# A change to a kernel

A Trainium2 kernel in raw Bass for eight cores. Each change is traced through the code before it is run; then its result is given, and at the end why.

## The inputs

From the reference program:

~~~python
kernel_name = 'mk_sandwich_d1_jaxref_1024_dc8a4d'
def setup_inputs(seed: int = 0):
    np.random.seed(seed)
    _w = jnp.asarray
    def _L0_attn_setup():
        import jax, jax.numpy as jnp
        import numpy as np
        D_MODEL = 1024
        N_HEAD = 16
        SEQ = 2048
        BATCH = 2
        key = jax.random.key(seed)
        x = jax.random.normal(key, (BATCH, SEQ, D_MODEL), dtype=jnp.float32)
        return {'x': x}
    _L0_attn_in = _L0_attn_setup()
    def _L0_ffn_setup():
        import jax, jax.numpy as jnp
        import numpy as np
        def _binarize(w):
            alpha = jax.lax.stop_gradient(jnp.mean(jnp.abs(w), axis=1, keepdims=True))
            bw = alpha * jnp.sign(w)
            return w + jax.lax.stop_gradient(bw - w)
        key = jax.random.key(seed)
        k1, k2, k3, k4, k5 = jax.random.split(key, 5)
        D, H = (1024, 4096)
        x = jax.random.normal(k1, (64, 196, D), dtype=jnp.float32)
        w1 = jax.random.normal(k2, (H, D), dtype=jnp.float32) * 0.02
        b1 = jax.random.normal(k3, (H,), dtype=jnp.float32) * 0.02
        w2 = jax.random.normal(k4, (D, H), dtype=jnp.float32) * 0.02
        b2 = jax.random.normal(k5, (D,), dtype=jnp.float32) * 0.02
        return {'x': x, 'w1': w1, 'b1': b1, 'w2': w2, 'b2': b2}
    _L0_ffn_in = _L0_ffn_setup()
    _d = {
        "L0_attn_x": _L0_attn_in["x"],
        "L0_ffn_w1": _L0_ffn_in["w1"],
        "L0_ffn_b1": _L0_ffn_in["b1"],
        "L0_ffn_w2": _L0_ffn_in["w2"],
        "L0_ffn_b2": _L0_ffn_in["b2"],
    }
    _x0 = _d["L0_attn_x"]
    _d["L0_attn_x"] = jax.random.normal(jax.random.fold_in(jax.random.key(seed), 1), (8, 4096, 1024), dtype=_x0.dtype)
    del _x0
    return _d
~~~

## The kernel

This version passes the check below.

~~~python
import numpy as np
import concourse.bass as bass
import concourse.mybir as mybir
from concourse import bass_utils as _bass_utils
from concourse.bass_utils import run_bass_kernel_spmd
if not getattr(_bass_utils, "_ldw_patch", False):
    _orig_run_command = _bass_utils.run_command
    def _run_command_ldw(argv, **kwargs):
        try:
            argv = ["--enable-ldw-opt=true" if a == "--enable-ldw-opt=false"
                    else a for a in argv]
        except TypeError:
            pass
        return _orig_run_command(argv, **kwargs)
    _bass_utils.run_command = _run_command_ldw
    _bass_utils._ldw_patch = True
F32 = mybir.dt.float32
BF16 = mybir.dt.bfloat16
SIGN = mybir.dt.float8e4
U8 = mybir.dt.uint8
AF = mybir.ActivationFunctionType
ALU = mybir.AluOpType
AX = mybir.AxisListType
P = 128
D = 1024
H = 16
HD = 64
HFF = 4096
EPS = 1e-5
S = 4096
NW = S // 512
KCN = S // 128
NP = H // 2
VW = 130
SHIFT = 56.0
NB = 4
NX = 4
STAGE = (20, 20, 22, 22, 24, 24, 26, 60)
LOAD_AT, LOAD, AHEAD, GATE = 12.0, 2.8, 9.0, 2.2
def plan():
    steps, first = [], []
    for w in range(NW):
        first.append(len(steps))
        for p in range(NP):
            for kc in range(4 * (w + 1)):
                steps.append((w, p, kc, max(0, P * (kc - 4 * w))))
    NS = len(steps)
    first.append(NS)
    order = []
    pe, act, dve, pool = 0.0, 0.0, 0.0, 0.0
    table = "exp"
    tiles = [("ln1", n) for n in range(8)]
    for w in range(NW):
        tiles += [("st", 4 * w + t) for t in range(4)]
        if w + 2 < NW:
            tiles += [("ln1", 4 * (w + 2) + t) for t in range(4)]
    stage_of = {t: 0 for t in tiles}
    ready = {t: 0.0 for t in tiles}
    loaded = {t: 7.0 + 3.0 * i for i, t in enumerate(tiles[:4])}
    xn_free = [0.0] * 4
    normed = [None] * NW
    t2_done = [None] * NW
    t1_done = [None] * NW
    steps_done = {}
    exp_done, mask_done, masks, sc_at = {}, {}, [], 0
    signed, turned, sign_done = 0, 0, {}
    w1_done, w2_done = None, None
    raw2_done = 0.0
    banks, uses, held = [0.0, 0.0], [0, 0], None
    piece = 0
    evac, gelu_done, gelu_next, half_done = {}, {}, 0, 0.0
    lnq, acc = [], {}
    def vector(at, cost):
        nonlocal dve
        dve = max(dve, at) + cost - 0.08
        return dve
    def power(at):
        nonlocal pool
        pool = max(pool, at) + 0.8
        return pool + 0.1
    def bank():
        return sum(uses) % 2 if held is None else 1 - held
    def spot(s):
        return s < NS and steps[s][2] >= 4 * steps[s][0] - 1
    def try_tiles():
        nonlocal pe, xn_free
        open_ = [i for i, t in enumerate(tiles) if stage_of[t] < 4][:4]
        for i in open_:
            t = tiles[i]
            kind, n = t
            w = n // 4
            st = stage_of[t]
            if i >= 4 and t not in loaded:
                if tiles[i - 4] not in steps_done:
                    break
                loaded[t] = steps_done[tiles[i - 4]] + (12.0 if pe < 150 else 6.0)
            if kind == "ln1":
                if w >= 2 and sc_at < first[w - 1] + (first[w] - first[w - 1]) * (n % 4 + 1) // 6:
                    continue
            elif normed[w] is None:
                continue
            if ready[t] > pe + 0.1:
                continue
            if st == 0:
                at = loaded[t] if kind == "ln1" else normed[w] + 0.1
                if at > pe + 0.1 or dve > pe + 0.5 or (w >= 2 and spot(sc_at)):
                    continue
                order.append(("ln1s", n) if kind == "ln1" else ("ystat", w, n % 4))
                ready[t] = power(vector(at, 1.75) + 0.1)
                stage_of[t] = 1
                return True
            if st == 1 and kind == "st":
                if loaded[t] > pe or dve > pe + 0.5 or (w >= 2 and spot(sc_at)):
                    continue
                order.append(("x1", w, n % 4))
                ready[t] = power(vector(ready[t], 3.1) + 0.1)
                stage_of[t] = 2
                return True
            if st in (1, 2):
                if i >= 8 and (stage_of[tiles[i - 4]] < 4 or xn_free[i % 4] > pe) or dve > pe + 0.5:
                    continue
                order.append(("ln1a", n) if kind == "ln1" else ("xn2", w, n % 4))
                ready[t] = vector(ready[t], 0.82) + 0.2
                stage_of[t] = 3
                return True
            b = bank()
            if banks[b] > pe or (i and stage_of[tiles[i - 1]] < 4):
                continue
            if kind == "st" and w >= 2 and piece < 128 * (w - 2) + 64:
                continue
            if kind == "st" and w == 1 and turned < 64:
                continue
            order.append(("t1", n) if kind == "ln1" else ("t2", w, n % 4))
            pe = max(pe, ready[t]) + 0.55
            uses[b] += 1
            banks[b] = vector(pe + 0.2, 0.7) + 0.1
            stage_of[t] = 4
            steps_done[t] = pe + 1.0
            xn_free[i % 4] = pe if kind == "st" else 1e9
            if kind == "ln1" and n % 4 == 3:
                xn_free = [pe + 8.0] * 4
            if n % 4 == 3:
                (t1_done if kind == "ln1" else t2_done)[w] = banks[b]
            return True
        return False
    def try_prep():
        nonlocal pe, act, dve, signed, turned, w1_done, w2_done
        if turned < signed:
            i = turned
            b = bank()
            if sign_done[i] <= pe and banks[b] <= pe:
                order.append(("w1b", i) if i < 32 else ("w2t", (i - 32) // 4, (i - 32) % 4))
                pe += 0.55
                uses[b] += 1
                banks[b] = vector(pe + 0.2, 0.7) + 0.1
                turned += 1
                if i == 31:
                    w1_done = pe + 1.0
                if i == 63:
                    w2_done = pe + 1.0
                return True
        i = signed
        if i < 64:
            if (turned >= i - 3 and LOAD_AT + LOAD * (i + 1) <= pe and act <= pe + GATE
                    and (i % 2 or dve <= pe + 1.2)):
                order.append(("w1a", i) if i < 32 else ("w2a", (i - 32) // 4, i % 4))
                act = max(act, pe) + (1.95 if i % 2 else 0.92)
                sign_done[i] = act + 0.1
                if i % 2 == 0:
                    sign_done[i] = max(sign_done[i], vector(pe, 1.21) + 0.1)
                signed += 1
                return True
        return False
    def kept(s):
        if s < 0:
            return True
        w, p, kc, c0 = steps[s]
        return w == 0 or kc < 4 * w + 3 or all(stage_of[("st", 4 * w - 4 + t)] >= 2 for t in range(4))
    def late(s):
        total = 0
        for w in range(NW - 1):
            a = first[w + 1] + STAGE[w]
            b = first[w + 2] + STAGE[w + 1]
            total += 128 * min(max(s - a, 0), b - a) // (b - a)
        return total
    def try_piece():
        nonlocal pe, piece, held, gelu_next
        if piece >= 128 * NW:
            return False
        w, i = piece // 128, piece % 128
        if i < 64:
            hc, half = i // 2, i % 2
            if half == 0:
                if t2_done[w] is None or t2_done[w] > pe or w1_done is None or w1_done > pe:
                    return False
                if w and hc < 8 and acc.get((w - 1, hc // 2), 1e9) > pe + 1.0:
                    return False
                b = bank()
                if banks[b] > pe:
                    return False
                if hc >= 8 and gelu_done.get((w, (hc - 8) // 4), 1e9) > pe + 1.0:
                    return False
                held = b
                uses[b] += 1
            order.append(("f1", w, hc, half))
            pe += 0.864
            if half:
                b, held = held, None
                banks[b] = vector(pe + 0.2, 0.81) + 0.1
                evac[(w, hc)] = banks[b]
        else:
            u, j = (i - 64) // 8, i % 8
            if gelu_done.get((w, j), 1e9) > pe:
                return False
            if j == 0:
                b = bank()
                if banks[b] > pe or w2_done is None:
                    return False
                held = b
                uses[b] += 1
            order.append(("f2", w, u // 2, u % 2, j))
            pe += 0.864
            if j == 7:
                b, held = held, None
                banks[b] = vector(pe + 0.2, 0.7) + 0.1
                vector(banks[b], 0.7)
                if u % 2:
                    lnq.append([0, w, u // 2, banks[b] + 0.6])
        piece += 1
        return True
    def try_gelu():
        nonlocal act, table, gelu_next
        w, b = gelu_next // 4, gelu_next % 4
        if w >= NW or evac.get((w, 8 * b + 7), 1e9) > pe + 0.2 or (w == 0 and w2_done is None and b >= 2):
            return False
        order.append(("gelu", w, b))
        act = max(act, pe) + (1.3 if table == "exp" else 0.0)
        table = "gelu"
        for i in range(2):
            act += 1.9
            gelu_done[(w, 2 * b + i)] = act + 0.1
        gelu_next += 1
        return True
    def try_last():
        if not lnq or lnq[0][3] > pe + 0.2 or dve > pe + 0.5:
            return False
        st, w, t, at = lnq[0]
        if st == 0:
            order.append(("ln3", w, t))
            lnq[0] = [1, w, t, power(vector(at, 1.75) + 0.1)]
        else:
            order.append(("fin", w, t))
            acc[(w, t)] = vector(at, 1.1) + 7.0
            lnq.pop(0)
        return True
    def put_mask(force):
        if masks and (force or exp_done[masks[0]] < pe + 0.3):
            s = masks.pop(0)
            order.append(("mask", s))
            mask_done[s] = vector(exp_done[s] + 0.1, 0.3) + 0.1
            return True
        return False
    av_at, norm_done = 0, 0.0
    def value(s, more=False):
        nonlocal pe, norm_done
        w, p, kc, c0 = steps[s]
        while s in masks:
            put_mask(True)
        order.append(("av", s))
        pe = max(pe, exp_done[s] + 0.1, mask_done.get(s, 0.0))
        if kc == 0:
            pe = max(pe, norm_done)
        pe += 0.03 * 2 * (4 - c0 // P) + (0.0 if more else 0.1)
        if kc == 4 * w + 3:
            order.append(("norm", w, p))
            norm_done = vector(pe + 0.2, 0.95) + 0.1
            if p == NP - 1:
                normed[w] = norm_done
    def step(s, more=False):
        nonlocal pe, act, table
        w, p, kc, c0 = steps[s]
        if s >= 2:
            pe = max(pe, exp_done[s - 2] + 0.1)
        order.append(("sc", s))
        pe += 0.216 * (512 - c0) / 512 + (0.0 if more else 0.1)
        act = max(act, pe + 0.25) + (1.3 if table != "exp" else 0.0)
        table = "exp"
        act += 0.1 + 0.82 * (512 - c0) / 512
        exp_done[s] = act
        if kc >= 4 * w:
            masks.append(s)
    while sc_at < NS or av_at < NS or piece < 128 * NW or lnq or try_last():
        while try_gelu() or put_mask(False):
            pass
        if try_last():
            continue
        if try_tiles() or try_prep():
            continue
        s = sc_at
        behind = piece < late(s)
        can = (s < NS and t1_done[steps[s][0]] is not None and t1_done[steps[s][0]] + 0.1 <= pe
               and (s < 2 or exp_done[s - 2] <= pe + 0.1) and kept(s - 2)
               and (s < first[1] or w2_done is not None or act <= pe + AHEAD))
        if behind and try_piece():
            continue
        if can:
            step(s)
            sc_at += 1
            two = (s >= 2 and s + 1 < NS and exp_done[s - 1] <= pe + 0.2 and kept(s - 1)
                   and t1_done[steps[s + 1][0]] is not None and t1_done[steps[s + 1][0]] + 0.1 <= pe)
            if two:
                step(s + 1, True)
                sc_at += 1
            if s >= 2:
                value(s - 2)
                av_at = s - 1
            if two:
                value(s - 1, True)
                av_at = s
            continue
        if s == NS and av_at < NS and exp_done[av_at] <= pe + 0.1:
            value(av_at)
            av_at += 1
            continue
        if try_piece():
            continue
        pe += 0.05
    return steps, order, tiles
def build_program():
    nc = bass.Bass("TRN2", target_bir_lowering=False)
    x_in = nc.dram_tensor("x_in", [KCN, P, D], F32, kind="ExternalInput").ap()
    w1_in = nc.dram_tensor("w1_in", [32, P, D], F32, kind="ExternalInput").ap()
    b1_in = nc.dram_tensor("b1_in", [P, 32], F32, kind="ExternalInput").ap()
    w2_in = nc.dram_tensor("w2_in", [8, P, HFF], F32, kind="ExternalInput").ap()
    b2_in = nc.dram_tensor("b2_in", [1, D], F32, kind="ExternalInput").ap()
    out_t = nc.dram_tensor("out", [KCN, P, D], F32, kind="ExternalOutput").ap()
    scr_a = nc.dram_tensor("scr_a", [1, D], F32, kind="Internal").ap()
    scr_k = nc.dram_tensor("scr_k", [NP, P, S], BF16, kind="Internal").ap()
    scr_v = nc.dram_tensor("scr_v", [NP, P, KCN, VW], BF16, kind="Internal").ap()
    def sb(name, shape, dtype):
        return nc.alloc_sbuf_tensor(name, shape, dtype).ap()
    ident = sb("ident", [P, P], BF16)
    tril01 = sb("tril01", [P, P], BF16)
    b2b = sb("b2b", [P, D], F32)
    stat = sb("stat", [P, 232], F32)
    taken = [0]
    def col(n):
        taken[0] += n
        return stat[:, taken[0] - n:taken[0]]
    mhalf, alpha1, b1_sb, a2p, alpha2, nby = col(1), col(32), col(32), col(32), col(8), col(KCN)
    bn = col(12)
    mv1, ve1, rs1 = [col(2) for _ in range(4)], [col(1) for _ in range(4)], [col(1) for _ in range(4)]
    mvy, vey, rsy = [col(2) for _ in range(4)], [col(1) for _ in range(4)], [col(1) for _ in range(4)]
    mv2, ve2, rs2 = [col(2) for _ in range(4)], [col(1) for _ in range(4)], [col(1) for _ in range(4)]
    mv3, ve3, rs3 = [col(2) for _ in range(4)], [col(1) for _ in range(4)], [col(1) for _ in range(4)]
    nb3 = [col(1) for _ in range(4)]
    rden = col(8).rearrange("p (h q) -> p h q", h=2)
    w1r = sb("w1r", [P, 32, 8, P], SIGN)
    w2r = sb("w2r", [P, 32, D], SIGN)
    al2b = sb("al2b", [P, D], F32)
    kt = [sb(f"kt{i}", [P, 512], BF16) for i in range(NB)]
    vt = [sb(f"vt{i}", [P, 4, VW], BF16) for i in range(NB)]
    kq = [sb(f"kq{i}", [P, NP, 512], BF16) for i in range(2)]
    PT = [sb(f"PT{i}", [P, 2, 512], BF16) for i in range(3)]
    xn2f = [sb(f"xn2f{i}", [P, 8, 512], BF16) for i in range(2)]
    y_win = sb("y_win", [P, 4, D], F32)
    xr = [sb(f"xr{i}", [P, D], F32) for i in range(NX)]
    xn = sb("xn", [P, NP, 4, VW], BF16)
    gh = nc.alloc_sbuf_tensor("gh", [P, 49152], U8)
    gbase = nc.lookup_mloc(gh).addr
    def at(name, shape, dtype, off):
        return nc.alloc_sbuf_tensor_at(name, shape, dtype, offset=gbase + off).ap()
    g = at("g", [P, 32, 512], BF16, 0)
    hst = at("hst", [P, 8, 512], F32, 32768)
    o2 = [at(f"o2_{t}", [P, D], F32, 32768 + 4096 * t) for t in range(4)]
    sw = [xn2f[1][:, 2 * i:2 * i + 2, :].rearrange("p a q -> p (a q)") for i in range(4)]
    w2raw = [at(f"w2raw{i}", [P, D], F32, 16384 + 4096 * i) for i in range(4)]
    v0 = at("v0", [P, NP, 4, VW], BF16, 0)
    w1raw = [at(f"w1raw{i}", [P, D], F32, 32768 + 4096 * i) for i in range(4)]
    ps_s = [nc.alloc_psum_tensor(f"ps_s{i}", [P, 2, 512], F32).ap() for i in range(2)]
    ps_av = nc.alloc_psum_tensor("ps_av", [P, 2, 512], F32).ap()
    ps_f = [nc.alloc_psum_tensor(f"ps_f{i}", [P, 512], F32).ap() for i in range(2)]
    ps_fb = [ps_f[i].bitcast(BF16) for i in range(2)]
    av_sum = bass.AP(ps_av.tensor, 0, [[1024, P], [512 + HD, 2], [66, 4]])
    av_val = bass.AP(ps_av.tensor, 1, [[1024, P], [512 - 1, 2], [66, 4], [1, HD]])
    steps, order, tiles = plan()
    TILE = {t: i for i, t in enumerate(tiles)}
    NS = len(steps)
    PLACE = {ev: i for i, ev in enumerate(order)}
    USE, uses, held = {}, [0, 0], None
    for ev in order:
        if (ev[0] in ("t1", "t2", "w1b", "w2t") or (ev[0] == "f1" and ev[3] == 0)
                or (ev[0] == "f2" and ev[4] == 0)):
            b = sum(uses) % 2 if held is None else 1 - held
            USE[ev] = (b, uses[b])
            uses[b] += 1
            if ev[0] in ("f1", "f2"):
                held = b
        elif (ev[0] == "f1" and ev[3] == 1) or (ev[0] == "f2" and ev[4] == 7):
            held = None
    def drained(eng, *events):
        for b in range(2):
            last = max([USE[ev][1] + 1 for ev in events if USE[ev][0] == b], default=0)
            if last:
                eng.wait_ge(s_free[b], last)
    VN, KN, VLAST, KLAST = {}, {}, {}, {}
    vlist, klist = [], []
    for w in range(1, NW):
        for p in range(NP):
            for c in range(w + 1):
                VN[(w, p, c)] = len(vlist)
                vlist.append((w, p, c))
                if c < w:
                    KN[(w, p, c)] = len(klist)
                    klist.append((w, p, c))
    for s, (w, p, kc, c0) in enumerate(steps):
        if w:
            VLAST[VN[(w, p, kc // 4)]] = s
        if kc < 4 * w:
            KLAST[KN[(w, p, kc // 4)]] = s
    PAIR_END = {(w, p): s for s, (w, p, kc, c0) in enumerate(steps) if kc == 4 * w + 3}
    MASKN, n = {}, 0
    for ev in order:
        if ev[0] == "mask":
            n += 1
            MASKN[ev[1]] = n
    sem = nc.alloc_semaphore
    s_cst = sem("s_cst")
    s_b1 = sem("s_b1")
    s_b2 = sem("s_b2")
    s_dv = sem("s_dv")
    s_sc = sem("s_sc")
    s_exp = sem("s_exp")
    s_mask = sem("s_mask")
    s_av = sem("s_av")
    s_norm = sem("s_norm")
    s_full = [sem(f"s_full{i}") for i in range(2)]
    s_free = [sem(f"s_free{i}") for i in range(2)]
    s_v = [sem(f"s_v{i}") for i in range(NB)]
    s_k = [sem(f"s_k{i}") for i in range(NB)]
    s_xr = [sem(f"s_xr{i}") for i in range(NX)]
    s_vwin0 = sem("s_vwin0")
    s_ve1 = sem("s_ve1")
    s_rs1 = sem("s_rs1")
    s_xn = sem("s_xn")
    s_vst = sem("s_vst")
    s_kst = sem("s_kst")
    s_vey = sem("s_vey")
    s_rsy = sem("s_rsy")
    s_x1 = sem("s_x1")
    s_x1st = [sem(f"s_x1st{t}") for t in range(4)]
    s_ve2 = sem("s_ve2")
    s_rs2 = sem("s_rs2")
    s_xn2 = sem("s_xn2")
    s_gel = sem("s_gel")
    s_ve3 = sem("s_ve3")
    s_rs3 = sem("s_rs3")
    s_fin = sem("s_fin")
    s_acc = [sem(f"s_acc{t}") for t in range(4)]
    s_w1d = [sem(f"s_w1d{i}") for i in range(4)]
    s_w1s = sem("s_w1s")
    s_w1r = sem("s_w1r")
    s_w2d = [sem(f"s_w2d{i}") for i in range(4)]
    s_w2s = sem("s_w2s")
    s_w2r = sem("s_w2r")
    s_w1a = sem("s_w1a")
    s_w2a = sem("s_w2a")
    s_al2 = sem("s_al2")
    s_al2st = sem("s_al2st")
    s_al2b = sem("s_al2b")
    with nc.Block() as block:
        @block.tensor
        def pe_program(pe):
            pe.wait_ge(s_cst, 7)
            for ev in order:
                name = ev[0]
                if name == "sc":
                    s = ev[1]
                    w, p, kc, c0 = steps[s]
                    pair = NP * w + p
                    if kc == 0 and p == 0:
                        drained(pe, *[("t1", 4 * w + t) for t in range(4)])
                    query = kq[w % 2][:, p, :]
                    if kc < 4 * w:
                        n = KN[(w, p, kc // 4)]
                        if kc % 4 == 0:
                            pe.wait_ge(s_k[n % NB], 16 * (n // NB + 1))
                        keys = kt[n % NB]
                    else:
                        keys = query
                    for h in range(2):
                        mm = pe.matmul(ps_s[s % 2][:, h, c0:512],
                                       keys[64 * h:64 * h + 64, P * (kc % 4):P * (kc % 4 + 1)],
                                       query[64 * h:64 * h + 64, c0:512],
                                       start=True, stop=True)
                        if h == 0 and s >= 2:
                            mm._wait_ge(s_exp, s - 1)
                    mm.then_inc(s_sc, 1)
                elif name == "av":
                    s = ev[1]
                    w, p, kc, c0 = steps[s]
                    pair = NP * w + p
                    if w == 0:
                        values = v0[:, p, kc, :]
                    else:
                        n = VN[(w, p, kc // 4)]
                        values = vt[n % NB][:, kc % 4, :]
                        if kc % 4 == 0:
                            pe.wait_ge(s_v[n % NB], 16 * (n // NB + 1))
                    if kc == 0 and pair >= 1:
                        pe.wait_ge(s_norm, pair)
                    if kc >= 4 * w:
                        pe.wait_ge(s_mask, MASKN[s])
                    first = True
                    for h in range(2):
                        for qb in range(c0 // P, 4):
                            mm = pe.matmul(ps_av[:, h, 66 * qb:66 * qb + 65],
                                           PT[s % 3][:, h, P * qb:P * (qb + 1)],
                                           values[:, 65 * h:65 * h + 65],
                                           start=(kc == 0 and qb == 0), stop=(kc == 4 * w + qb),
                                           skip_group_check=True)
                            if first:
                                mm._wait_ge(s_exp, s + 1)
                                first = False
                    mm.then_inc(s_av, 1)
                elif name == "t1":
                    tc = ev[1]
                    b, u = USE[ev]
                    pe.wait_ge(s_xn, tc + 1)
                    rows = (v0 if tc < 4 else xn)[:, :, tc % 4, :]
                    for a in range(NP):
                        tr = pe.transpose(ps_fb[b][:, P * a:P * (a + 1)], rows[:, a, 1:P + 1], ident)
                        if a == 0 and u:
                            tr._wait_ge(s_free[b], u)
                    tr.then_inc(s_full[b], 1)
                elif name == "t2":
                    w, t = ev[1:]
                    b, u = USE[ev]
                    n = 4 * w + t
                    pe.wait_ge(s_xn2, n + 1)
                    for a in range(8):
                        tr = pe.transpose(ps_fb[b][:, P * a:P * (a + 1)],
                                          xn[:, a, t, 1:P + 1], ident)
                        if a == 0 and u:
                            tr._wait_ge(s_free[b], u)
                    tr.then_inc(s_full[b], 1)
                elif name == "f1":
                    w, hc, half = ev[1:]
                    b, u = USE[("f1", w, hc, 0)]
                    if half == 0:
                        if hc == 0:
                            drained(pe, *[("t2", w, t) for t in range(4)])
                        if w == 0:
                            drained(pe, ("w1b", hc))
                    for c in range(4 * half, 4 * half + 4):
                        mm = pe.matmul(ps_f[b], w1r[:, hc, c, :],
                                       xn2f[w % 2][:, c, :], start=(c == 0), stop=(c == 7))
                        if c == 0 and u:
                            mm._wait_ge(s_free[b], u)
                    if half:
                        mm.then_inc(s_full[b], 1)
                elif name == "f2":
                    w, t, dh, j = ev[1:]
                    b, u = USE[("f2", w, t, dh, 0)]
                    if t == 0 and dh == 0:
                        pe.wait_ge(s_gel, 8 * w + j + 1)
                        if w == 0 and j == 0:
                            drained(pe, *[("w2t", dc, i) for dc in range(8) for i in range(4)])
                    for k in range(4 * j, 4 * j + 4):
                        mm = pe.matmul(ps_f[b], g[:, k, P * t:P * (t + 1)],
                                       w2r[:, k, 512 * dh:512 * (dh + 1)],
                                       start=(k == 0), stop=(k == 31))
                        if k == 0 and u:
                            mm._wait_ge(s_free[b], u)
                    if j == 7:
                        mm.then_inc(s_full[b], 1)
                elif name == "w1b":
                    hc = ev[1]
                    b, u = USE[ev]
                    pe.wait_ge(s_w1s, hc + 1)
                    for a in range(8):
                        tr = pe.transpose(ps_fb[b][:, P * a:P * (a + 1)],
                                          sw[hc % 4][:, P * a:P * (a + 1)], ident)
                        if a == 0 and u:
                            tr._wait_ge(s_free[b], u)
                    tr.then_inc(s_full[b], 1)
                elif name == "w2t":
                    dc, i = ev[1:]
                    b, u = USE[ev]
                    pe.wait_ge(s_w2s, 4 * dc + i + 1)
                    for a in range(8):
                        tr = pe.transpose(ps_fb[b][:, P * a:P * (a + 1)],
                                          sw[i][:, P * a:P * (a + 1)], ident)
                        if a == 0 and u:
                            tr._wait_ge(s_free[b], u)
                    tr.then_inc(s_full[b], 1)
        @block.scalar
        def act_program(act):
            for ev in order:
                name = ev[0]
                if name == "sc":
                    s = ev[1]
                    c0 = steps[s][3]
                    exp = act.activation(PT[s % 3][:, :, c0:512], ps_s[s % 2][:, :, c0:512], AF.Exp,
                                         bias=-SHIFT, scale=0.125).then_inc(s_exp, 1)
                    if s >= 3 and PLACE[("av", s - 3)] > PLACE[ev]:
                        exp._wait_ge(s_av, s - 2)
                    else:
                        exp._wait_ge(s_sc, s + 1)
                elif name == "gelu":
                    w, b = ev[1:]
                    if w == 0 and b == 0:
                        act.wait_ge(s_vwin0, 16)
                    if w == 0 and b == 2:
                        drained(act, *[("w2t", 7, i) for i in range(4)])
                        act.wait_ge(s_w2r, 16)
                    drained(act, *[("f1", w, 8 * b + i, 0) for i in range(8)])
                    for i in range(2):
                        act.activation(g[:, 8 * b + 4 * i:8 * b + 4 * i + 4, :].rearrange("p a q -> p (a q)"),
                                       hst[:, 4 * i:4 * i + 4, :].rearrange("p a q -> p (a q)"),
                                       AF.Gelu).then_inc(s_gel, 1)
                elif name == "w1a":
                    hc = ev[1]
                    if hc >= 4:
                        b, u = USE[("w1b", hc - 4)]
                        act.wait_ge(s_full[b], u + 1)
                    act.wait_ge(s_w1d[hc % 4], 16 * (hc // 4 + 1))
                    if hc % 2:
                        act.activation(sw[hc % 4], w1raw[hc % 4], AF.Abs,
                                       accum_out=alpha1[:, hc:hc + 1]).then_inc(s_w1a, 1)
                        act.wait_ge(s_w1a, hc // 2 + 1)
                    act.activation(sw[hc % 4], w1raw[hc % 4], AF.Sign).then_inc(s_w1s, 1)
                elif name == "w2a":
                    dc, q = ev[1:]
                    n = 4 * dc + q
                    b, u = USE[("w2t", dc - 1, q) if dc else ("w1b", 28 + q)]
                    act.wait_ge(s_full[b], u + 1)
                    act.wait_ge(s_w2d[n % 4], 16 * (n // 4 + 1))
                    if n % 2:
                        act.activation(sw[q], w2raw[n % 4], AF.Abs,
                                       accum_out=a2p[:, n:n + 1]).then_inc(s_w2a, 1)
                        act.wait_ge(s_w2a, n // 2 + 1)
                    act.activation(sw[q], w2raw[n % 4], AF.Sign).then_inc(s_w2s, 1)
        @block.vector
        def dve_program(dve):
            own, O2_DONE = [0], {}
            def mark(inst):
                own[0] += 1
                inst.then_inc(s_dv, 1)
                return own[0]
            def mean_and_variance(src, mv, ve, s_out):
                for hf in range(2):
                    k = mark(dve.bn_stats(bn[:, 6 * hf:6 * hf + 6], src[:, 512 * hf:512 * (hf + 1)]))
                k = mark(dve.bn_aggr(mv, bn)._wait_ge(s_dv, k))
                dve.tensor_scalar_add(ve, mv[:, 1:2], EPS)._wait_ge(s_dv, k).then_inc(s_out, 1)
            def x_is_loaded(i):
                dve.wait_ge(s_xr[i % NX], 16 * (i // NX + 1))
            def xn_is_free(i):
                if i >= 8:
                    kind, n = tiles[i - 4]
                    if kind == "ln1":
                        dve.wait_ge(s_vst, 16 * (n // 4))
                    b, u = USE[("t1", n) if kind == "ln1" else ("t2", n // 4, n % 4)]
                    dve.wait_ge(s_full[b], u + 1)
            for ev in order:
                name = ev[0]
                if name == "mask":
                    s = ev[1]
                    c0 = steps[s][3]
                    blk = PT[s % 3][:, :, c0:c0 + P]
                    dve.tensor_mul(blk, blk, tril01.unsqueeze(1).to_broadcast([P, 2, P])
                                   )._wait_ge(s_exp, s + 1).then_inc(s_mask, 1)
                elif name == "norm":
                    w, p = ev[1:]
                    k = mark(dve.reciprocal(rden, av_sum
                                            )._wait_ge(s_av, PAIR_END[(w, p)] + 1))
                    dve.tensor_mul(y_win[:, :, P * p:P * (p + 1)].rearrange("p q (h c) -> p h q c", h=2),
                                   av_val,
                                   rden.unsqueeze(3).to_broadcast([P, 2, 4, HD])
                                   )._wait_ge(s_dv, k).then_inc(s_norm, 1)
                elif name == "ln1s":
                    tc = ev[1]
                    i = TILE[("ln1", tc)]
                    x_is_loaded(i)
                    mean_and_variance(xr[i % NX], mv1[tc % 4], ve1[tc % 4], s_ve1)
                elif name == "ln1a":
                    tc = ev[1]
                    i = TILE[("ln1", tc)]
                    xn_is_free(i)
                    rows = (v0 if tc < 4 else xn)[:, :, tc % 4, :]
                    dve.tensor_scalar(out=rows[:, :, 1:P + 1],
                                      in0=xr[i % NX].rearrange("p (a c) -> p a c", c=P),
                                      scalar1=mv1[tc % 4][:, 0:1], scalar2=rs1[tc % 4],
                                      op0=ALU.subtract, op1=ALU.mult
                                      )._wait_ge(s_rs1, tc + 1).then_inc(s_xn, 1)
                elif name == "t1":
                    tc = ev[1]
                    b, u = USE[ev]
                    w = tc // 4
                    if tc % 4 == 0 and w >= 2:
                        dve.wait_ge(s_kst, 16 * (w - 1))
                        dve.wait_ge(s_sc, PAIR_END[(w - 2, NP - 1)] + 1)
                    dve.tensor_copy(kq[w % 2][:, :, P * (tc % 4):P * (tc % 4 + 1)],
                                    ps_fb[b].rearrange("p (a q) -> p a q", q=P)
                                    )._wait_ge(s_full[b], u + 1).then_inc(s_free[b], 1)
                elif name == "ystat":
                    w, t = ev[1:]
                    n = 4 * w + t
                    if t == 0:
                        dve.wait_ge(s_norm, NP * (w + 1))
                    mean_and_variance(y_win[:, t, :], mvy[t], vey[t], s_vey)
                elif name == "x1":
                    w, t = ev[1:]
                    n = 4 * w + t
                    i = TILE[("st", n)]
                    x_is_loaded(i)
                    dve.scalar_tensor_tensor(out=nby[:, n:n + 1], in0=mvy[t][:, 0:1], scalar=-1.0,
                                             in1=rsy[t], op0=ALU.mult, op1=ALU.mult
                                             )._wait_ge(s_rsy, n + 1)
                    dve.scalar_tensor_tensor(out=xr[i % NX], in0=y_win[:, t, :], scalar=rsy[t],
                                             in1=xr[i % NX], op0=ALU.mult, op1=ALU.add
                                             ).then_inc(s_x1, 1)
                    dve.wait_ge(s_x1, n + 1)
                    mean_and_variance(xr[i % NX], mv2[t], ve2[t], s_ve2)
                elif name == "xn2":
                    w, t = ev[1:]
                    n = 4 * w + t
                    i = TILE[("st", n)]
                    xn_is_free(i)
                    dve.tensor_scalar(out=xn[:, :, t, 1:P + 1],
                                      in0=xr[i % NX].rearrange("p (a c) -> p a c", c=P),
                                      scalar1=mv2[t][:, 0:1], scalar2=rs2[t],
                                      op0=ALU.subtract, op1=ALU.mult
                                      )._wait_ge(s_rs2, n + 1).then_inc(s_xn2, 1)
                elif name == "t2":
                    w, t = ev[1:]
                    b, u = USE[ev]
                    dve.tensor_copy(xn2f[w % 2][:, :, P * t:P * (t + 1)],
                                    ps_fb[b].rearrange("p (a q) -> p a q", q=P)
                                    )._wait_ge(s_full[b], u + 1).then_inc(s_free[b], 1)
                elif name == "f1" and ev[3] == 1:
                    w, hc = ev[1], ev[2]
                    b, u = USE[("f1", w, hc, 0)]
                    if hc >= 8 and hc % 4 == 0:
                        dve.wait_ge(s_gel, 8 * w + (hc - 8) // 4 + 1)
                    if hc == 0 and w == 0:
                        dve.wait_ge(s_b1, 16)
                        dve.wait_ge(s_w1s, 32)
                        dve.wait_ge(s_w1a, 16)
                        dve.wait_ge(s_w1r, 16)
                        k = mark(dve.tensor_scalar_mul(alpha1, alpha1, 1.0 / D))
                        dve.wait_ge(s_dv, k)
                    if hc < 8 and hc % 2 == 0 and w:
                        dve.wait_ge(s_acc[hc // 2], 16 * w)
                    dve.tensor_scalar(out=hst[:, hc % 8, :], in0=ps_f[b],
                                      scalar1=alpha1[:, hc:hc + 1], scalar2=b1_sb[:, hc:hc + 1],
                                      op0=ALU.mult, op1=ALU.add
                                      )._wait_ge(s_full[b], u + 1).then_inc(s_free[b], 1)
                elif name == "f2" and ev[4] == 7:
                    w, t, dh = ev[1:4]
                    b, u = USE[("f2", w, t, dh, 0)]
                    if w == 0 and t == 0 and dh == 0:
                        dve.wait_ge(s_b2, 16)
                        dve.wait_ge(s_al2b, 16)
                    half = o2[t][:, 512 * dh:512 * (dh + 1)]
                    dve.tensor_mul(half, ps_f[b], al2b[:, 512 * dh:512 * (dh + 1)]
                                   )._wait_ge(s_full[b], u + 1).then_inc(s_free[b], 1)
                    O2_DONE[(w, t, dh)] = mark(
                        dve.tensor_add(half, half, b2b[:, 512 * dh:512 * (dh + 1)])._wait_ge(s_free[b], u + 1))
                elif name == "ln3":
                    w, t = ev[1:]
                    dve.wait_ge(s_dv, O2_DONE[(w, t, 1)])
                    mean_and_variance(o2[t], mv3[t], ve3[t], s_ve3)
                elif name == "fin":
                    w, t = ev[1:]
                    n = 4 * w + t
                    k = mark(dve.scalar_tensor_tensor(out=nb3[t], in0=mv3[t][:, 0:1], scalar=rs3[t],
                                                      in1=nby[:, n:n + 1], op0=ALU.mult,
                                                      op1=ALU.subtract)._wait_ge(s_rs3, n + 1))
                    dve.tensor_scalar(out=o2[t], in0=o2[t], scalar1=rs3[t], scalar2=nb3[t],
                                      op0=ALU.mult, op1=ALU.subtract
                                      )._wait_ge(s_dv, k).then_inc(s_fin, 1)
                elif name == "w1b":
                    hc = ev[1]
                    b, u = USE[ev]
                    dve.tensor_copy(w1r[:, hc, :, :].rearrange("p c q -> p (c q)"), ps_fb[b], saturate=False
                                    )._wait_ge(s_full[b], u + 1).then_inc(s_free[b], 1)
                elif name == "w1a" and ev[1] % 2 == 0:
                    hc = ev[1]
                    dve.tensor_reduce(alpha1[:, hc:hc + 1], w1raw[hc % 4], axis=AX.X, op=ALU.add,
                                      apply_absolute_value=True
                                      )._wait_ge(s_w1d[hc % 4], 16 * (hc // 4 + 1)
                                                 ).then_inc(s_w1r, 1)
                elif name == "w2a" and ev[2] % 2 == 0:
                    dc, q = ev[1:]
                    n = 4 * dc + q
                    dve.tensor_reduce(a2p[:, n:n + 1], w2raw[n % 4], axis=AX.X, op=ALU.add,
                                      apply_absolute_value=True
                                      )._wait_ge(s_w2d[n % 4], 16 * (n // 4 + 1)).then_inc(s_w2r, 1)
                elif name == "w2t":
                    dc, i = ev[1:]
                    b, u = USE[ev]
                    dve.tensor_copy(w2r[:, 8 * i:8 * i + 8, P * dc:P * (dc + 1)],
                                    ps_fb[b].rearrange("p (a q) -> p a q", q=P), saturate=False
                                    )._wait_ge(s_full[b], u + 1).then_inc(s_free[b], 1)
                    if (dc, i) == (7, 3):
                        dve.wait_ge(s_w2a, 16)
                        k = mark(dve.tensor_reduce(alpha2, a2p.rearrange("p (d q) -> p d q", q=4), axis=AX.X,
                                                   op=ALU.add)._wait_ge(s_w2r, 16))
                        dve.tensor_scalar_mul(alpha2, alpha2, 1.0 / HFF)._wait_ge(s_dv, k).then_inc(s_al2, 1)
        @block.gpsimd
        def pool_program(pool):
            pool.memset(xn[:, :, :, 0:VW:VW - 1], 1.0).then_inc(s_cst, 1)
            pool.memset(ident, 0.0).then_inc(s_cst, 1)
            pool.affine_select(out=ident, in_=ident, compare_op=ALU.not_equal, fill=1.0,
                               base=0, pattern=[[-1, P]], channel_multiplier=1
                               )._wait_ge(s_cst, 2).then_inc(s_cst, 1)
            pool.memset(tril01, 1.0).then_inc(s_cst, 1)
            pool.affine_select(out=tril01, in_=tril01, compare_op=ALU.is_ge, fill=0.0,
                               base=0, pattern=[[1, P]], channel_multiplier=-1
                               )._wait_ge(s_cst, 4).then_inc(s_cst, 1)
            pool.memset(mhalf, -0.5).then_inc(s_cst, 1)
            pool.memset(v0[:, :, :, 0:VW:VW - 1], 1.0).then_inc(s_cst, 1)
            pool.wait_ge(s_cst, 7)
            def load_w1raw(hc):
                pool.dma_start(out=w1raw[hc % 4], in_=w1_in[hc]).then_inc(s_w1d[hc % 4], 16)
            def load_w2raw(n):
                pool.dma_start(out=w2raw[n % 4], in_=w2_in[n // 4][:, D * (n % 4):D * (n % 4 + 1)]
                               ).then_inc(s_w2d[n % 4], 16)
            for hc in range(4):
                load_w1raw(hc)
            for ev in order:
                name = ev[0]
                if name == "ln1s":
                    tc = ev[1]
                    pool.tensor_tensor(out=rs1[tc % 4], in0=ve1[tc % 4], in1=mhalf, op=ALU.pow
                                       )._wait_ge(s_ve1, tc + 1).then_inc(s_rs1, 1)
                elif name == "ystat":
                    w, t = ev[1:]
                    n = 4 * w + t
                    pool.tensor_tensor(out=rsy[t], in0=vey[t], in1=mhalf, op=ALU.pow
                                       )._wait_ge(s_vey, n + 1).then_inc(s_rsy, 1)
                elif name == "x1":
                    w, t = ev[1:]
                    n = 4 * w + t
                    pool.tensor_tensor(out=rs2[t], in0=ve2[t], in1=mhalf, op=ALU.pow
                                       )._wait_ge(s_ve2, n + 1).then_inc(s_rs2, 1)
                elif name == "ln3":
                    w, t = ev[1:]
                    n = 4 * w + t
                    pool.tensor_tensor(out=rs3[t], in0=ve3[t], in1=mhalf, op=ALU.pow
                                       )._wait_ge(s_ve3, n + 1).then_inc(s_rs3, 1)
                elif name == "fin":
                    w, t = ev[1:]
                    n = 4 * w + t
                    pool.wait_ge(s_x1st[t], 16 * (w + 1))
                    pool.wait_ge(s_fin, n + 1)
                    pool.dma_start(out=out_t[n], in_=o2[t], accum_op=ALU.add).then_inc(s_acc[t], 16)
                elif name == "w1a":
                    hc = ev[1]
                    if 1 <= hc < 29:
                        pool.wait_ge(s_w1s, hc)
                        pool.wait_ge(s_w1r, (hc + 1) // 2)
                        load_w1raw(hc + 3)
                    if hc >= 28:
                        load_w2raw(hc - 28)
                elif name == "w2a":
                    n = 4 * ev[1] + ev[2]
                    if 1 <= n < 29:
                        pool.wait_ge(s_w2s, n)
                        pool.wait_ge(s_w2r, (n + 1) // 2)
                        load_w2raw(n + 3)
            for t in range(4):
                pool.wait_ge(s_acc[t], 16 * NW)
            for t in range(4):
                pool.wait_ge(s_x1st[t], 16 * NW)
        @block.sync
        def sp_program(sp):
            wanted, rows = [], [0]
            def load_v(n):
                if n < len(vlist):
                    wanted.append(n)
                while wanted and rows[0] >= 4 * vlist[wanted[0]][2] + 4:
                    n = wanted.pop(0)
                    w, p, c = vlist[n]
                    if p == 0 and c == 0:
                        sp.wait_ge(s_vwin0, 16)
                    if p == 0 and c == w:
                        sp.wait_ge(s_vst, 16 * w)
                    sp.dma_start(out=vt[n % NB], in_=scr_v[p, :, 4 * c:4 * c + 4, :]
                                 ).then_inc(s_v[n % NB], 16)
            def load_k(n):
                if n < len(klist):
                    w, p, c = klist[n]
                    if p == 0 and c == w - 1:
                        sp.wait_ge(s_kst, 16 * w)
                    sp.dma_start(out=kt[n % NB], in_=scr_k[p, :, 512 * c:512 * (c + 1)]
                                 ).then_inc(s_k[n % NB], 16)
            def load_x(i):
                if i < len(tiles):
                    sp.dma_start(out=xr[i % NX], in_=x_in[tiles[i][1]]).then_inc(s_xr[i % NX], 16)
            def stored_x(n):
                i = TILE[("st", n)] + NX
                if i < len(tiles):
                    sp.wait_ge(s_xn2, n + 1)
                    sp.wait_ge(s_x1st[n % 4], 16 * (n // 4 + 1))
                    load_x(i)
            for i in range(NX):
                load_x(i)
            sp.dma_start(out=b1_sb, in_=b1_in).then_inc(s_b1, 16)
            sp.dma_start(out=b2b, in_=b2_in.to_broadcast([P, D])).then_inc(s_b2, 16)
            for n in range(NB):
                load_v(n)
            for ev in order:
                name = ev[0]
                if name == "sc":
                    s = ev[1]
                    w, p, kc, c0 = steps[s]
                    if kc < 4 * w and kc % 4 == 3:
                        n = KN[(w, p, kc // 4)]
                        if n + NB < len(klist):
                            sp.wait_ge(s_sc, s + 1)
                            load_k(n + NB)
                    if (w, p, kc) == (0, NP - 1, 0):
                        for n in range(NB):
                            load_k(n)
                elif name == "av":
                    s = ev[1]
                    w, p, kc, c0 = steps[s]
                    if w and kc % 4 == 3:
                        n = VN[(w, p, kc // 4)]
                        if n + NB < len(vlist):
                            sp.wait_ge(s_av, s + 1)
                            load_v(n + NB)
                elif name == "ln1a":
                    tc = ev[1]
                    i = TILE[("ln1", tc)]
                    sp.wait_ge(s_xn, tc + 1)
                    if tc == 3:
                        sp.wait_ge(s_cst, 7)
                        sp.dma_start(out=scr_v[:, :, 0:4, :].rearrange("a p t c -> p a (t c)"),
                                     in_=v0.rearrange("p a t c -> p a (t c)")).then_inc(s_vwin0, 16)
                    elif tc % 4 == 3:
                        sp.dma_start(out=scr_v[:, :, tc - 3:tc + 1, :].rearrange("a p t c -> p a (t c)"),
                                     in_=xn.rearrange("p a t c -> p a (t c)")).then_inc(s_vst, 16)
                    load_x(i + NX)
                    rows[0] = tc + 1
                    load_v(len(vlist))
                elif name == "t1":
                    tc, w = ev[1], ev[1] // 4
                    if tc % 4 == 3 and w + 1 < NW:
                        drained(sp, *[("t1", 4 * w + t) for t in range(4)])
                        sp.dma_start(out=scr_k[:, :, 512 * w:512 * (w + 1)].rearrange("a p q -> p a q"),
                                     in_=kq[w % 2]).then_inc(s_kst, 16)
                    if tc % 4 == 0 and w >= 2:
                        stored_x(4 * w - 5)
                elif name == "x1":
                    n = 4 * ev[1] + ev[2]
                    sp.wait_ge(s_x1, n + 1)
                    sp.dma_start(out=out_t[n], in_=xr[TILE[("st", n)] % NX]).then_inc(s_x1st[n % 4], 16)
                elif name == "t2" and ev[2]:
                    stored_x(4 * ev[1] + ev[2] - 1)
                elif name == "ystat" and ev[1:] == (NW - 1, 0):
                    stored_x(4 * NW - 5)
                elif name == "w2t" and ev[1:] == (7, 3):
                    sp.wait_ge(s_al2, 1)
                    sp.dma_start(out=scr_a.rearrange("o (c p) -> p (o c)", p=P), in_=alpha2,
                                 allow_slow_non_contiguous=True).then_inc(s_al2st, 16)
                elif name == "f2" and ev[1:] == (0, 0, 0, 0):
                    sp.wait_ge(s_al2st, 16)
                    sp.dma_start(out=al2b, in_=scr_a.to_broadcast([P, D])).then_inc(s_al2b, 16)
    return nc
def kernel(L0_attn_x, L0_ffn_w1, L0_ffn_b1, L0_ffn_w2, L0_ffn_b2):
    x = np.ascontiguousarray(np.asarray(L0_attn_x, dtype=np.float32))
    w1 = np.ascontiguousarray(np.asarray(L0_ffn_w1, dtype=np.float32)).reshape(32, P, D)
    b1 = np.ascontiguousarray(np.asarray(L0_ffn_b1, dtype=np.float32).reshape(32, P).T)
    w2 = np.ascontiguousarray(np.asarray(L0_ffn_w2, dtype=np.float32)).reshape(8, P, HFF)
    b2 = np.ascontiguousarray(np.asarray(L0_ffn_b2, dtype=np.float32)).reshape(1, D)
    nc = build_program()
    in_maps = [{"x_in": np.ascontiguousarray(x[b].reshape(S // P, P, D)),
                "w1_in": w1, "b1_in": b1, "w2_in": w2, "b2_in": b2}
               for b in range(8)]
    res = run_bass_kernel_spmd(nc, in_maps, core_ids=list(range(8)))
    return np.stack([np.asarray(r["out"]).reshape(S, D) for r in res.results],
                    axis=0)
~~~

## The check

Each version is built for the chip and then run in the instruction-level simulator with its race detector on. The run must end, and the outputs must be finite and agree with the reference within bounds. A version can fail by a data race, a semaphore race, a deadlock, NaN or inf, wrong values, a read of memory that it has not written, or a refusal by the build. The simulator fills memory that was never written with NaN and refuses most reads of bytes that still belong to an earlier tile. The race detector takes semaphore waits and drains, with what follows from them, as order. Queue order serves between TensorE's matmuls and transposes, except in the row-tile case below; on another engine it does not order a compute instruction's write after an earlier compute instruction's read, whatever the distance. It also counts as data races, when nothing orders them, two engines on one PSUM bank and 32-partition quadrant, reads included; two matmuls from different row tiles of one tiling mode into one bank and quadrant; and two Pool instructions in which different Q7 cores both read or both write the same 16 partitions, the cores being counted from each operand's start partition. A wait on an engine's compute instruction covers its earlier compute instructions. Most reads of SBUF or PSUM bytes last written under another tensor's name are refused, padding included.

## Change 1, to the kernel above

~~~diff
--- before.py
+++ after.py
@@ -905,14 +905,18 @@
                     sp.wait_ge(s_xn2, n + 1)
                     sp.wait_ge(s_x1st[n % 4], 16 * (n // 4 + 1))
                     load_x(i)
+            first_values = 1 + max(PLACE[("sc", PAIR_END[(0, NP - 1)] - 3)], PLACE[("ln1a", 7)])
             for i in range(NX):
                 load_x(i)
             sp.dma_start(out=b1_sb, in_=b1_in).then_inc(s_b1, 16)
             sp.dma_start(out=b2b, in_=b2_in.to_broadcast([P, D])).then_inc(s_b2, 16)
             for n in range(NB):
                 load_v(n)
-            for ev in order:
+            for place, ev in enumerate(order):
                 name = ev[0]
+                if place == first_values:
+                    rows[0] = 8
+                    load_v(len(vlist))
                 if name == "sc":
                     s = ev[1]
                     w, p, kc, c0 = steps[s]
@@ -944,8 +948,9 @@
                         sp.dma_start(out=scr_v[:, :, tc - 3:tc + 1, :].rearrange("a p t c -> p a (t c)"),
                                      in_=xn.rearrange("p a t c -> p a (t c)")).then_inc(s_vst, 16)
                     load_x(i + NX)
-                    rows[0] = tc + 1
-                    load_v(len(vlist))
+                    if tc >= 8:
+                        rows[0] = tc + 1
+                        load_v(len(vlist))
                 elif name == "t1":
                     tc, w = ev[1], ev[1] // 4
                     if tc % 4 == 3 and w + 1 < NW:
~~~

### Trace

1. Hunks, in diff order.
 - Hunk 1 computes `first_values` from `PLACE`. The loop in `sp_program` becomes an `enumerate`, and at that place `rows[0] = 8` and `load_v(len(vlist))` run. It touches `wanted`, `rows`, `vt[0..3]`, `s_v[0..3]`, and the waits on `s_vwin0` and `s_vst`.
 - Hunk 2 guards the `ln1a` drain with `tc >= 8`, so tc 0 to 7 no longer move `rows` or drain `wanted`.

2. Keys and place. Window 0 has 8 pairs of 4 steps, so `PAIR_END[(0, 7)]` is 31 and the key is `("sc", 28)`, that is step (0,7,0). `("ln1a", 7)` also occurs once. Later events certainly follow both, so the `place == first_values` branch fires exactly once.

3. First trips. `load_v(0..3)` before the loop appends (1,0,0), (1,0,1), (1,1,0) and (1,1,1). `rows[0]` is 0, and 0 >= 4 fails, so nothing is issued. Formerly n=0 went out at ln1a 3, n=1 to 3 at ln1a 7. Now at `first_values`, with rows 8, needs of 4, 8, 4, 8 are all met and four loads go out in the same order. `load_v(len(vlist))` appends nothing.

4. Are the bytes of `scr_v` written before these loads? For (1,0,0) the call still does `sp.wait_ge(s_vwin0, 16)`; that store is issued at ln1a 3. For (1,0,1) it does `sp.wait_ge(s_vst, 16)`; that store is issued at ln1a 7, before `first_values`. The p=1 loads come later on SP, behind both waits.

5. Could SP block ahead of its own producer? Both stores are SP DMAs issued at earlier places, and their own waits are `s_xn` and `s_cst`. The first PE consumer is av 32, which waits `s_v[0] >= 16`. The plan emits sc 32 only after t1 7 (hence ln1a 7) and after sc 28, and av 32 follows sc 32. The new place is therefore ahead of av 32. The first SP `av` event that calls `load_v(n + NB)` is s=35, later still, so n=4 cannot overtake n=0. No cycle appears.

6. Can `rows[0] = 8` lower a larger value? ln1 tile 8 belongs to w=2, whose gate demands sc_at past `first[1]` = 32 plus a sixth of window 1. So ln1a 8 follows sc 28 and ln1a 7. Rows goes 0, 8, 9, up to 32, monotone.

7. Does `s_vst` stay unambiguous? The second `s_vst` store is at ln1a 11. SP has passed its wait for 16 before that, at `first_values`, as step 6 orders it. DVE also waits `s_vst` 16 before overwriting `xn` at tile 8 through `xn_is_free`. In the final window, ln1a 31 sets rows to 32, enough for c=7.

8. Which side orders leave with the moved waits? SP formerly sat on `s_vwin0` and `s_vst` at ln1a 3 and 7. Overwriting `v0` by gelu has its own `act.wait_ge(s_vwin0, 16)`; `xn` has step 7; the `xr` reloads have `sp.wait_ge(s_xn, tc + 1)`, kept ahead of `load_x`. None leans on the moved waits.

9. What about `s_kst`? The store at t1 3 and the one at t1 7 share it, and `load_k(0)` at sc 28 waits for 16. If t1 7 precedes sc 28, both may be in flight. Formerly the `s_vst` wait at ln1a 7 fell between them, on a later DMA of the same queue. The Trainium skill's DMA page says completion is not FIFO per issuing engine, though each increment is strongly ordered on its SDMA engine; so on silicon that wait did lend some order when both transfers use all 16 engines. No printed wait named `s_kst` there before the change either. A checker that infers the old order from queue order would infer that the first `s_kst` store completes before the second as well; one that does not would have objected already. This leaves some residual doubt.

10. `vt[0..3]` are fresh at the first loads; reuse is held by `sp.wait_ge(s_av, s + 1)`, and each `s_v` slot still counts 16 per load. Operands, shapes and space are unaltered.

11. Weighing. The change only delays four loads, and their waits travel inside `load_v`. The riskiest access is the late read of `scr_v` into `vt[1]`, closed by `sp.wait_ge(s_vst, 16 * w)`. The shared `s_kst` is the remaining doubt. A pass is forecast.

Verdict before the run: it passes the check (chance of passing: 86 in 100).

### Result

The version failed with a semaphore race.

~~~text
SemaphoreRace: SP (I-20957) waits for semaphore $130 s_kst >= 16, which can be met by SP (I-20944) (incremented it to 16) and also by SP (I-20956) (incremented it to 32): on hardware the wait may pass after either.
~~~

## Trying a fix

Step 9 found this fault. I-20957 is the wait for `s_kst` 16 in `load_k(0)`; I-20944 is the store at t1 3 (to 16) and I-20956 the one at t1 7 (to 32). Each later store must be issued only after the earlier count.

~~~diff
--- before.py
+++ after.py
@@ -956,4 +956,6 @@
                     if tc % 4 == 3 and w + 1 < NW:
                         drained(sp, *[("t1", 4 * w + t) for t in range(4)])
+                        if w:
+                            sp.wait_ge(s_kst, 16 * w)
                         sp.dma_start(out=scr_k[:, :, 512 * w:512 * (w + 1)].rearrange("a p q -> p a q"),
                                      in_=kq[w % 2]).then_inc(s_kst, 16)
~~~

Store w now goes out only once `s_kst` has reached 16 * w, so its increments follow all those that any wait for 16 * w counts, in `load_k` and on DVE alike. The awaited stores are already issued on SP, so no cycle arises. The delayed loads stay in place. For `s_vst`, DVE's `xn_is_free` wait and `s_xn` order the second store. A hidden second race is the small remaining risk. Chance of passing: 93 in 100.

The patched version passed the check.

The run confirms that the added wait cures the race, though the patched version was not run on a chip. It gives up the overlap of the first two `scr_k` stores that change 1 had allowed. "Each later store must be issued only after the earlier count" is too strong: a store ordered after every wait for that count would be safe too. The patch's wait is needed only for the second store: from window 2 on, `stored_x`'s `s_x1st` waits already covered the previous store. Giving the first two stores separate semaphores would also serve.

## Why change 1 failed

By the check's wait rule, an uncounted increment is safe when ordered after the wait or after the counted increments. Before the change, `load_v`'s `s_vst` wait at `ln1a` 7 supplied the latter: it covers the SP DMAs issued earlier. On a chip, the Trainium skill's DMA page says, two DMAs in flight can fill one count early, so `kt` could receive unfinished `scr_k` rows. Harm by this kernel was not run.

The trace in hindsight. Step 9 reached the pair, kept only a residual doubt, and argued the rest away: "A checker that infers the old order from queue order would infer that the first `s_kst` store completes before the second as well". That assumed queue order alone carried the proof. It was a wait on a later DMA that carried it, and the wait had moved. Step 9 also left "If t1 7 precedes sc 28" open. In that case `PLACE[("ln1a", 7)]` is the smaller term of the `max`, so the new loads come after `load_k(0)`, whose position at `(w, p, kc) == (0, NP - 1, 0)` is printed.

Step 8's "None leans on the moved waits" is false if it is taken to cover every side order: it checked `v0`, `xn` and `xr` but not the semaphores of other stores. That `t1` 3 precedes `ln1a` 7 follows from `open_`, which holds only four unfinished tiles while `t1` runs in order. Step 9's remark that no printed wait named `s_kst` between the stores was true but beside the point. Step 11's "The riskiest access is the late read of `scr_v` into `vt[1]`" is wrong as well: that read was closed by its own wait, and the access at risk was the read of `scr_k` into `kt`.

To carry over. When a change delays a wait on a DMA's semaphore, list the earlier DMAs of that queue which the wait also covered. For each of their semaphores, check whether a later increment is now ordered neither after the wait for the first count nor after the increments which that wait counts.
